# A change to a kernel

A Trainium2 kernel in raw Bass. Each change is traced through the code before it is run; then its result is given, and at the end why.

## The inputs

From the reference program:

~~~python
kernel_name = 'mk_flamingo_gated_d2_seqx_r4_1784e0'
~~~

The reference program's inputs, by name, type and shape:

~~~text
x: float32 [4, 512, 512]
itok_BxS_13_99985: int32 [4, 512]
ctx_2048: float32 [4, 512, 512]
g_xattn: float32 [2]
g_ffn: float32 [2]
L0_ffn_w_gate: float32 [2048, 512]
L0_ffn_w_up: float32 [2048, 512]
L0_ffn_w_down: float32 [512, 2048]
L1_xattn_gamma: float32 []
L1_ffn_gate_w: float32 [512, 64]
L1_ffn_bias: float32 [64]
L1_ffn_w_gate: float32 [64, 512, 192]
L1_ffn_w_up: float32 [64, 512, 192]
L1_ffn_w_down: float32 [64, 192, 512]
L1_ffn_ws_gate: float32 [512, 192]
L1_ffn_ws_up: float32 [512, 192]
L1_ffn_ws_down: float32 [192, 512]
~~~

## The kernel

This version passes the check below. Parts that the changes do not touch are left out, as marked.

~~~python
from contextlib import ExitStack, contextmanager
import numpy as np
import concourse.bass as bass
from concourse import mybir
F32 = mybir.dt.float32
BF16 = mybir.dt.bfloat16
FP8 = mybir.dt.float8e4
F32R = mybir.dt.float32r
I32 = mybir.dt.int32
I16 = mybir.dt.int16
ALU = mybir.AluOpType
ACT = mybir.ActivationFunctionType
AX = mybir.AxisListType
P = 128
D = 512
B, S = 4, 512
T = B * S
NT = T // P
KD = D // P
EPS = 1e-5
VOCAB = 25000
E0 = 4
SLOTS = NT + E0 - 1
# ... lines 24 to 26 left out
BLK = 32
# ... lines 28 to 43 left out
ROWS = T + CAP
RW = D + E1
def need(eng, sem, value):
    if isinstance(value, int) and value <= 0:
        return
    eng.wait_ge(sem, value)
# ... lines 50 to 52 left out
    def __init__(self, eng, sem, done=0):
        self.eng, self.sem, self.fixed = eng, sem, done
        self.turn, self.per = None, 0
    def link(self, ins, plain=False):
        ins.then_inc(self.sem, 1)
        self.fixed += 1
        self.eng.wait_ge(self.sem, self.fixed if self.turn is None else self.turn * self.per + self.fixed)
        if plain:
            stand(self.eng)
        return ins
# ... lines 63 to 71 left out
def build(nc, x, ids, ctx, g_xattn, g_ffn, w_gate, w_up, w_down, gamma, gate_w, bias,
# ... lines 73 to 77 left out
    gain = nc.dram_tensor("gain", [T + SLOTS * P, D], F32, kind="Internal").ap()
    rows = nc.dram_tensor("rows", [ROWS, RW], F32, kind="Internal").ap()
    odd_sum = nc.dram_tensor("odd_sum", [ROWS, D], F32, kind="Internal").ap()
    with ExitStack() as st:
        def sb(name, shape, dt=F32):
            return st.enter_context(nc.sbuf_tensor(name, shape, dt))
        def sem(name):
            return st.enter_context(nc.semaphore(name))
# ... lines 86 to 91 left out
        X = sb("X", [P, NT, D])
        CT = sb("CT", [P, B, KD, S])
        SLAB = sb("SLAB", [P, 48 * 256])
# ... lines 95 to 99 left out
        neg_half = sb("neg_half", [P, 1])
# ... lines 101 to 122 left out
        x_in = sem("x_in")
        ids_in, g_in = sem("ids_in"), sem("g_in")
# ... lines 125 to 136 left out
        y_stored = [sem(f"y_stored{r}") for r in range(2)]
# ... lines 138 to 194 left out
        gain_v = gain[0:T, :].rearrange("(i p) d -> p i d", p=P)
        PARTS = ((0, 1), (1, 4), (4, 8), (8, NT))
        def blocks(a, n=BLK):
            return a.rearrange("p (b n) -> p b n", n=n)
        def spread(a, n=BLK):
            return a.unsqueeze(2).to_broadcast([a.shape[0], a.shape[1], n])
# ... lines 201 to 204 left out
        def live(i, shift, low=0, high=NT):
            return not isinstance(i, int) or low <= i + shift < high
        yg_in = [sem(f"yg_in{r}") for r in range(4)]
        x1_ready, rstd1_ready, hinv_ready, hy_ready, hc_ready, qh_ready = (
            sem(n) for n in ("x1_ready", "rstd1_ready", "hinv_ready", "hy_ready", "hc_ready", "qh_ready"))
        hn_ready = sem("hn_ready")
# ... lines 211 to 216 left out
        NBH, NBI = D // BLK, HI // BLK
        hn = arena(2 * D).rearrange("p (r d) -> p r d", r=2)
        hy = arena(D)
        hmax = arena(NBH)
        hm = arena(2 * NBH).rearrange("p (r n) -> p r n", r=2)
        hinv = arena(NBH)
        hc = arena(D // 4, FP8)
        qh = arena(D, BF16).rearrange("p (r d) -> p r d", r=2)
# ... lines 225 to 243 left out
        AHEAD = 4
        R1 = 8
        st1 = arena(R1 * 6).rearrange("p (r n) -> p r n", r=R1)
        mv1 = arena(R1 * 2).rearrange("p (r n) -> p r n", r=R1)
        rs1 = arena(R1 * 2).rearrange("p (r n) -> p r n", r=R1)
# ... lines 249 to 257 left out
        stats3_ready, rstd3_ready, zero2_set, spare_stored, sw_in, bias_in = (
            sem(n) for n in ("stats3_ready", "rstd3_ready", "zero2_set", "spare_stored", "sw_in", "bias_in"))
# ... lines 260 to 265 left out
        pv_done, x_added, x3_ready = (sem(n) for n in ("pv_done", "x_added", "x3_ready"))
# ... lines 267 to 281 left out
        zero2 = arena(RW)
# ... lines 283 to 294 left out
        PW = 7
# ... lines 296 to 314 left out
        def load_pair(sp, t, read=None, used_up=None):
            gate_up, down = spots[t % PW]
            for n in range(2):
                need(sp, read, 2 * (t - PW) + n + 1)
                for g, view in enumerate((ew_gate_v, ew_up_v)):
                    dst = gate_up[:, KD * F1 * (2 * n + g):KD * F1 * (2 * n + g + 1)]
                    sp.dma_start(dst, view[:, 2 * t + n, :]).then_inc(ew_in[t % PW][0], 16)
            need(sp, used_up, t - PW + 1)
            sp.dma_start(down, ew_down_v[:, t, :]).then_inc(ew_in[t % PW][0], 16)
        def row_deviations(pool, own, g):
            four = slice(4 * g, 4 * g + 4)
            pool.wait_ge(stats3_ready, g + 1)
            own.link(pool.tensor_scalar(rstd[:, four], mv[:, four, 1], EPS, None, ALU.add))
            pool.tensor_tensor(rstd[:, four], rstd[:, four], neg_half[:, 0:1].to_broadcast([P, 4]), ALU.pow).then_inc(rstd3_ready, 1)
        xn_ready, xn_turned, xnt_out = (sem(n) for n in ("xn_ready", "xn_turned", "xnt_out"))
        xn_stored, XN0 = k_in, 16 * NT // 4
        lg_done, lg_out, lg_turned, score_ready = sem("lg_done"), sem("lg_out"), sem("lg_turned"), sem("score_ready")
# ... lines 332 to 340 stand in the diff
        GEC = GROUPS + TOPG
        used[0] = 0
        scores_sb = arena(NE).rearrange("p (i e) -> p i e", e=E1)
# ... lines 344 to 353 left out
        sh = arena(KD * D).rearrange("p (n d) -> p n d", n=KD)
        hs = [ct_flat[:, 2 * T + NE:2 * T + NE + SW], ct_flat[:, 3 * T + NE:3 * T + NE + SW]]
# ... lines 356 to 362 left out
        keys = xnb.rearrange("p r d -> p (r d)")[:, 0:T // 2]
        sc_b = ct_flat[:, 0:NE].rearrange("p (i e) -> p i e", e=E1)
        tmp = ct_flat[:, NE:2 * NE].rearrange("p (i e) -> p i e", e=E1)
        lgb = ct_flat[:, 2 * T - 2 * D:2 * T].rearrange("p (r d) -> p r d", r=2)
        both = ct_flat[0:CAP, T:T + 2 * E1].rearrange("p (h e) -> p h e", h=2)
        list_c = ct_flat[0:CAP, T + 2 * E1:T + 3 * E1]
        selw = ct_flat[:, 2 * T:2 * T + NE].rearrange("p (i e) -> p i e", e=E1)
        keyt_flat = ct_flat[:, 3 * T:3 * T + NE]
        keyt = keyt_flat.rearrange("p (n h e) -> p h n e", h=2, e=E1)
        half_lists = ct_flat[:, NE:NE + CAP]
        emp = ct_flat[0:CAP, T + 3 * E1:T + 5 * E1].rearrange("p (n e) -> p n e", n=2)
# ... lines 374 to 379 stand in the diff
            return 2 * g + m + 1
        TURN = (0, 1, 4, 5)
        def rest_of(a):
# ... lines 383 to 385 left out
        GR, OR, PAIRS = 8, 6, E1 // 2
        g_in6 = [sem(f"gathered{r}") for r in range(GR)]
        added = [sem("even_added"), sem("odd_added")]
# ... lines 389 to 401 stand in the diff
        sg = arena(2 * F1).rearrange("p (r f) -> p r f", r=2)
        h6 = arena(4 * F1).rearrange("p (r n f) -> p r n f", r=2, n=2)
        assert used[0] <= SHARED
# ... lines 405 to 408 left out
        def gate_up_of(e):
            return spots[e // 2 % PW][0][:, 2 * KD * F1 * (e % 2):2 * KD * F1 * (e % 2 + 1)].rearrange("p (n k f) -> p n k f", n=2, k=KD)
        def down_of(t):
            return spots[t % PW][1].rearrange("p (m d) -> p m d", m=3)
        with nc.Block() as block:
            @block.sync
            def _(sp):
# ... lines 416 to 420 left out
                sp.dma_start(idi[0:NT, :], ids_v).then_inc(ids_in, 16)
                for b in range(B):
                    sp.dma_start(X[:, 4 * b:4 * b + 4, :], ctx_v[:, 4 * b:4 * b + 4, :]).then_inc(c_in[b], 16)
                load_w(0)
                sp.dma_start(gates[:, 0:2], g_xattn.rearrange("(a n) -> a n", a=1).to_broadcast([P, 2])).then_inc(g_in, 16)
                sp.dma_start(gates[:, 2:4], g_ffn.rearrange("(a n) -> a n", a=1).to_broadcast([P, 2])).then_inc(g_in, 16)
                sp.dma_start(gam[:, :], gamma.rearrange("(a n) -> a n", a=1).to_broadcast([P, 1])).then_inc(g_in, 16)
                sp.wait_ge(h_in[0], 16)
                load_w(1)
                for j in range(SLOTS):
                    if j in TILED and tile_at(j) + 2 < NT:
                        load_w(tile_at(j) + 2)
# ... lines 433 to 438 stand in the diff
                    sp.wait_ge(halves_in[h], HALVES0 + 16 * i)
                    sp.dma_start_transpose(IT[:, HI * h:HI * (h + 1)].rearrange("p (k s) -> p k s", s=P),
                                           qi[:, i % 2, h, :]).then_inc(halves_in[h], 16)
                def turn_q(i):
                    sp.wait_ge(qh_ready, i + 1)
                    need(sp, gu_done, 4 * i - 4)
                    sp.wait_ge(queries_in, QUERIES0 + 16 * (i - 1))
                    sp.dma_start_transpose(QT[:, i % 2, :].rearrange("p (k s) -> p k s", s=P), qh[:, i % 2, :]).then_inc(queries_in, 16)
                for i in range(NT):
                    if i:
                        turn_i(i - 1, 0)
                        turn_i(i - 1, 1)
                    if i + 1 < NT:
                        turn_q(i + 1)
                sp.wait_ge(iy_ready, 2 * NT - 2)
                for i in range(4):
                    sp.dma_start(keys4[:, i, :], ctx_v[:, i, :]).then_inc(k_in[i], 16)
                sp.wait_ge(gu_done, 4 * NT)
                sp.wait_ge(down_done, NT)
                for t in range(2):
                    load_pair(sp, t)
# ... lines 460 to 463 left out
                sp.dma_start(biasb, bias.rearrange("(a n) -> a n", a=1).to_broadcast([P, E1])).then_inc(bias_in, 16)
# ... lines 465 to 467 left out
                for h in range(2):
                    sp.dma_start(wsd[h * FR:(h + 1) * FR, 1, :], sw_down[P:F1, :]).then_inc(sw_in, 16)
                sp.wait_ge(zero2_set, 1)
# ... lines 471 to 508 stand in the diff
                own.link(pool.memset(ident[:, :], 0.0))
                own.link(pool.affine_select(out=ident[:, :], in_=ident[:, :], compare_op=ALU.not_equal, fill=1.0,
# ... lines 511 to 516 left out
                pool.memset(neg_half[:, :], -0.5).then_inc(made, 1)
# ... lines 518 to 525 left out
                def gather(j):
                    need(pool, h_turned, j - HR + 1)
                    pool.indirect_dma_start(hin[:, j % HR, :], None, x_rows,
                                            bass.IndirectOffsetOnAxis(ap=token[:, j:j + 1], axis=0)).then_inc(h_in[j % HR], 16)
                def deviation(j):
                    r = j % 4
                    pool.wait_ge(h_stats, j + 1)
                    own.link(pool.tensor_scalar(hrs[:, r, 0:1], hmv[:, r, 1:2], EPS, None, ALU.add))
                    own.link(pool.tensor_tensor(hrs[:, r, 0:1], hrs[:, r, 0:1], neg_half[:, 0:1], ALU.pow))
                    pool.tensor_scalar(hrs[:, r, 1:2], hmv[:, r, 0:1], hrs[:, r, 0:1], -1.0, ALU.mult, ALU.mult).then_inc(h_rstd, 1)
                def normal(n):
                    pool.wait_ge(winv_ready, n + 1)
                    need(pool, wu_ready, n - 1)
                    pool.tensor_tensor(blocks(wy[:, n % 2, :]), blocks(wraw[:, n % 2, :]), spread(winv[:, n % 4, :]),
                                       ALU.mult).then_inc(wy_ready, 1)
# ... lines 541 to 547 left out
                def scatter(j):
# ... lines 549 to 551 left out
                    pool.indirect_dma_start(gain, bass.IndirectOffsetOnAxis(ap=target[:, j:j + 1], axis=0),
                                            ysb[:, j % 2, :], None).then_inc(y_stored[j % 2], 16)
                for j in range(SLOTS):
# ... lines 555 to 562 left out
                    if j + HR < SLOTS:
                        gather(j + HR)
                for n in REST[1:]:
                    normal(n)
                scatter(SLOTS - 1)
# ... lines 568 to 574 stand in the diff
                    if i < AHEAD:
                        pool.wait_ge(x1_ready, i + n)
                    else:
                        pool.wait_ge(entered, ENTERED0 + i + n - AHEAD)
                    need(pool, hn_ready, i + n - R1)
                    own.link(pool.tensor_scalar(rs1[:, r:r + n, 0], mv1[:, r:r + n, 1], EPS, None, ALU.add))
                    own.link(pool.tensor_tensor(rs1[:, r:r + n, 0], rs1[:, r:r + n, 0], neg_half[:, 0:1].to_broadcast([P, n]), ALU.pow))
                def offset_x(i, n):
                    r = i % R1
                    own.link(pool.tensor_tensor(rs1[:, r:r + n, 1], mv1[:, r:r + n, 0], rs1[:, r:r + n, 0], ALU.mult))
                    pool.tensor_scalar(rs1[:, r:r + n, 1], rs1[:, r:r + n, 1], -1.0, None, ALU.mult).then_inc(rstd1_ready, 1)
                def normal_h(i):
                    pool.wait_ge(hinv_ready, i + 1)
                    need(pool, hc_ready, i)
                    pool.tensor_tensor(blocks(hy), blocks(hn[:, i % 2, :]), spread(hinv), ALU.mult).then_inc(hy_ready, 1)
                def back_h(i, par):
                    pool.wait_ge(hc_ready, i + 1)
                    if i == 2:
                        pool.wait_ge(qh_turned, 1)
                    elif i > 2:
                        pool.wait_ge(queries_in, QUERIES0 + 16 * (i - 2))
                    pool.tensor_tensor(blocks(qh[:, par, :]), blocks(hc), spread(hm[:, par, :]), ALU.mult).then_inc(qh_ready, 1)
                def normal_i(i, h, par):
                    pool.wait_ge(iinv_ready, i * 2 + (h + 1))
                    need(pool, ic_ready, i * 2 + (h - 1))
                    pool.tensor_tensor(blocks(iy[:, h, :]), blocks(inter[:, par, h, :]), spread(iinv[:, h, :]),
                                       ALU.mult).then_inc(iy_ready, 1)
                def back_i(i, h, par):
                    pool.wait_ge(ic_ready, i * 2 + (h + 1))
                    if i >= 2:
# ... lines 605 to 615 stand in the diff
                def step(i, par):
                    if live(i, -1):
                        back_i(i - 1, 1, 1 - par)
                    if live(i, 1):
                        back_h(i + 1, 1 - par)
                    if i % 2 and i + AHEAD < NT:
                        deviation_x(i + AHEAD - 1, 2)
                        offset_x(i + AHEAD - 1, 2)
                    if live(i, 0):
                        normal_i(i, 0, par)
                    if live(i, 2):
                        normal_h(i + 2)
# ... lines 628 to 633 left out
                def query_deviations(g):
# ... lines 635 to 638 left out
                    own.link(pool.tensor_scalar(rstd[:, tiles], mv[:, tiles, 1], EPS, None, ALU.add))
                    own.link(pool.tensor_tensor(rstd[:, tiles], rstd[:, tiles],
                                                neg_half[:, 0:1].to_broadcast([P, 4]), ALU.pow))
                    pool.tensor_scalar(rstd[:, tiles], rstd[:, tiles], SCALE, None, ALU.mult).then_inc(rstd2_ready, 1)
# ... lines 643 to 646 left out
                for s in range(STEPS4):
# ... lines 648 to 650 left out
                    for h in range(2):
                        last = pool.tensor_tensor(prob[s % 4][:, h, :], prob[s % 4][:, h, :],
                                                  rec[:, s % 4, h:h + 1].to_broadcast([P, D]), ALU.mult)
                    last.then_inc(p_ready, 1)
                    if s == 0:
                        pool.memset(zero2, 0.0).then_inc(zero2_set, 1)
# ... lines 657 to 659 left out
                own.link(pool.iota(keyi, pattern=[[-P, NT]], base=T, channel_multiplier=-1))
                own.link(pool.iota(rowi, pattern=[[0, 1]], base=T, channel_multiplier=1))
# ... lines 662 to 666 left out
                def shared_product(g):
                    for m in range(2):
                        pool.wait_ge(ssil_ready, up_count(g, m))
                        pool.wait_ge(ub_ready, up_count(g, m))
# ... lines 671 to 684 stand in the diff
                    pool.indirect_dma_start(xg[0:CAP, e % GR, :], None, rows,
                                            bass.IndirectOffsetOnAxis(ap=idx[0:CAP, e:e + 1], axis=0)).then_inc(g_in6[e % GR], 16)
                def add(e):
                    need(pool, added[e % 2], e // 2 * 16)
                    pool.wait_ge(o_ready, e + 1)
                    pool.indirect_dma_start((out, odd_sum)[e % 2], bass.IndirectOffsetOnAxis(ap=idx[0:CAP, e:e + 1], axis=0),
                                            ob[0:CAP, e % OR, :], None, compute_op=ALU.add).then_inc(added[e % 2], 16)
                pool.wait_ge(idx_ready, 1)
# ... lines 693 to 710 stand in the diff
                    add(e)
                    if e + GR + 2 < E1:
                        gather(e + GR + 2)
# ... lines 714 to 724 stand in the diff
                own.link(dve.memset(scan[:, :, 0:PAD, :], 0.0))
                dve.wait_ge(ids_in, 16)
                dve.tensor_copy(idf[0:NT, :], idi[0:NT, :]).then_inc(idf_ready, 1)
                dve.wait_ge(id_turned, 1)
                own.link(dve.tensor_copy(tid, bank(0)[:, 0:NT]))
                for n, low in enumerate(BOUNDS):
                    own.link(dve.tensor_scalar(ge[:, n, :], tid, float(low), None, ALU.is_ge))
                own.link(dve.tensor_scalar(hot[:, :, 0], tid, float(BOUNDS[0]), None, ALU.is_lt))
                own.link(dve.tensor_tensor(hot[:, :, 1], ge[:, 0, :], ge[:, 1, :], ALU.subtract))
                own.link(dve.tensor_tensor(hot[:, :, 2], ge[:, 1, :], ge[:, 2, :], ALU.subtract))
                dve.tensor_copy(hot[:, :, 3], ge[:, 2, :]).then_inc(hot_ready, 1)
                dve.wait_ge(iota_set, 3)
                own.link(dve.tensor_scalar(cnt[:, 12:12 + SLOTS + 1], iota_f[:, 0:SLOTS + 1], float(P), None, ALU.mult))
# ... lines 738 to 741 left out
                while stride < NT:
                    own.link(dve.tensor_tensor(scan[:, 1 - a, PAD:], scan[:, a, PAD:], scan[:, a, PAD - stride:PAD + NT - stride], ALU.add))
# ... lines 744 to 746 left out
                own.link(dve.tensor_tensor(cmp, total.unsqueeze(2).to_broadcast([P, E0, NT]),
                                           cnt[:, 12:12 + NT].unsqueeze(1).to_broadcast([P, E0, NT]), ALU.is_gt))
# ... lines 749 to 767 left out
                dve.tensor_tensor(picks[:, :, 1, :], at_tile, iota_f[:, 0:NT].unsqueeze(2).to_broadcast([P, NT, SLOTS]),
                                  ALU.mult).then_inc(picks_ready, 1)
# ... lines 770 to 777 left out
                dve.scalar_tensor_tensor(out=token, in0=cnt[:, 64:64 + SLOTS], scalar=float(P), in1=bank(3)[:, 0:SLOTS],
                                         op0=ALU.mult, op1=ALU.add).then_inc(token_ready, 1)
# ... lines 780 to 784 left out
                dve.tensor_tensor(target, pads[:, 0, :], token, ALU.add).then_inc(target_ready, 1)
# ... lines 786 to 790 left out
                def scales(n):
# ... lines 792 to 795 left out
                    dve.tensor_scalar(winv[:, n % 4, :].bitcast(I16), wm[:, n % 4, :, 0].bitcast(I16), -1.0, float(254 << 7),
                                      ALU.mult, ALU.add).then_inc(winv_ready, 1)
                def push(n):
                    dve.wait_ge(ws_ready, n + 1)
                    dve.scalar_tensor_tensor(out=wu, in0=ws[:, n % 2, :], scalar=W_BASE, in1=wy[:, n % 2, :],
                                             op0=ALU.add, op1=ALU.add).then_inc(wu_ready, 1)
                def pull(n):
                    dve.wait_ge(wu_ready, n + 1)
                    dve.scalar_tensor_tensor(out=wc[:, n % 2, :], in0=ws[:, n % 2, :], scalar=W_BASE, in1=wu,
                                             op0=ALU.add, op1=ALU.subtract).then_inc(wc_ready, 1)
# ... lines 806 to 809 left out
                    dve.tensor_tensor(twos(wq[:, n % 2, :]), twos(wc[:, n % 2, :]),
                                      wm[:, n % 4].unsqueeze(2).to_broadcast([P, NB3, BLK // 2, 2]), ALU.mult).then_inc(wq_ready, 1)
                def twos(a):
                    return a.rearrange("p (b n two) -> p b n two", n=BLK // 2, two=2)
                def measure(j):
# ... lines 815 to 817 left out
                    dve.bn_aggr(hmv[:, j % 4, :], hst[:, j % 4, :]).then_inc(h_stats, 1)
                def product(j):
                    dve.wait_ge(sil_ready, j + 1)
                    need(dve, a_turned, j - 1)
                    dve.tensor_tensor(prod[:, j % 2, :], sil[:, j % 2, :], bank(2 + j % 2), ALU.mult).then_inc(a_ready, 1)
# ... lines 823 to 851 left out
                def enter(i):
                    dve.wait_ge(yg_in[next(n for n, (low, high) in enumerate(PARTS) if low <= i < high)], 16)
                    own.link(dve.bn_stats(st1[:, i % R1, :], X[:, i, :]))
                    dve.bn_aggr(mv1[:, i % R1, :], st1[:, i % R1, :]).then_inc(x1_ready, 1)
                def measure_h(i, par):
                    dve.wait_ge(hn_ready, i + 1)
                    need(dve, hy_ready, i)
                    need(dve, qh_ready, i - 1)
                    own.link(dve.tensor_reduce(hmax, blocks(hn[:, par, :]), AX.X, ALU.max, apply_absolute_value=True))
                    own.link(dve.tensor_tensor(hm[:, par, :].bitcast(I32), hmax.bitcast(I32), mask_c[:, 0:NBH], ALU.bitwise_and))
                    dve.tensor_tensor(hinv.bitcast(I32), inv_c[:, 0:NBH], hm[:, par, :].bitcast(I32), ALU.subtract).then_inc(hinv_ready, 1)
                def cast_h(i):
                    dve.wait_ge(hy_ready, i + 1)
                    need(dve, qh_ready, i)
                    dve.scalar_tensor_tensor(out=hc, in0=hy, scalar=A_TOP, in1=floor_c.to_broadcast([P, D]),
                                             op0=ALU.min, op1=ALU.max, saturate=False).then_inc(hc_ready, 1)
                def product_i(i, c, par):
# ... lines 869 to 871 left out
                    dve.tensor_tensor(inter[:, par, c // 2, (c % 2) * D:(c % 2 + 1) * D], gsil[:, c % 2, :], bank(2 + c % 2),
                                      ALU.mult).then_inc(inter_ready, 1)
                def measure_i(i, h, par):
# ... lines 875 to 877 left out
                    own.link(dve.tensor_reduce(imax, blocks(inter[:, par, h, :]), AX.X, ALU.max, apply_absolute_value=True))
                    own.link(dve.tensor_tensor(im[:, par, h, :].bitcast(I32), imax.bitcast(I32), mask_c, ALU.bitwise_and))
                    dve.tensor_tensor(iinv[:, h, :].bitcast(I32), inv_c, im[:, par, h, :].bitcast(I32), ALU.subtract).then_inc(iinv_ready, 1)
                def cast_i(i, h):
                    dve.wait_ge(iy_ready, i * 2 + (h + 1))
                    need(dve, iq_ready, i * 2 + (h - 1))
                    dve.scalar_tensor_tensor(out=ic[:, h, :], in0=iy[:, h, :], scalar=A_TOP, in1=floor_c.to_broadcast([P, HI]),
                                             op0=ALU.min, op1=ALU.max, saturate=False).then_inc(ic_ready, 1)
                def leave(i):
                    dve.wait_ge(down_done, i + 1)
                    dve.scalar_tensor_tensor(out=X[:, i, :], in0=bank(7), scalar=tgate[:, 5:6], in1=X[:, i, :],
                                             op0=ALU.mult, op1=ALU.add).then_inc(down_read, 1)
                def measure_x(i):
                    dve.wait_ge(down_read, i + 1)
                    own.link(dve.bn_stats(stats[:, i, :], X[:, i, :]))
                    last = dve.bn_aggr(mv[:, i, :], stats[:, i, :])
                    last.then_inc(x2_ready, 1)
                dve.wait_ge(y_out, SLOTS)
# ... lines 896 to 906 stand in the diff
                    dve.tensor_scalar(qn[:, i % 2, :], X[:, i, :], mv[:, i, 0:1], rstd[:, i:i + 1],
                                      ALU.subtract, ALU.mult).then_inc(q_ready, 1)
                def largest(s):
                    dve.wait_ge(s_done, s + 1)
                    need(dve, e_ready, s - 3)
                    dve.tensor_reduce(nmax[:, s % 4, :], bank(2 * (s % 2), 2).rearrange("p (h d) -> p h d", h=2), AX.X, ALU.max,
# ... lines 913 to 924 left out
                def leave_v(i):
                    dve.wait_ge(pv_done, i + 1)
                    dve.scalar_tensor_tensor(out=X[:, i, :], in0=bank(VBANK), scalar=tgate[:, 4:5], in1=X[:, i, :],
                                             op0=ALU.mult, op1=ALU.add).then_inc(x_added, 1)
                def measured(i):
                    dve.wait_ge(x_added, i + 1)
                    dve.bn_stats(stats[:, i, :], X[:, i, :]).then_inc(x3_ready, 1)
# ... lines 932 to 971 left out
                def row(i):
# ... lines 973 to 977 left out
                    dve.tensor_scalar(xnb[:, i % 8, :], X[:, i, :], mv[:, i, 0:1], rstd[:, i:i + 1],
                                      ALU.subtract, ALU.mult).then_inc(xn_ready, 1)
# ... lines 980 to 983 left out
                for g in range(1, GROUPS4):
                    if g == GROUPS4 - 2:
                        dve.wait_ge(p_turned, 2 * STEPS4)
                        dve.wait_ge(spare_stored, 64)
# ... lines 988 to 1025 left out
                def route(h):
# ... lines 1027 to 1030 left out
                    high, low = most[:, 0:half // 2], most[:, half // 2:half]
# ... lines 1032 to 1063 left out
                    dve.scalar_tensor_tensor(out=keyt[:, h], in0=ext[:, tiles, 0:E1], scalar=-1.5 * BIG, in1=spread(keyc[:, tiles], E1),
                                             op0=ALU.is_le, op1=ALU.mult).then_inc(key_ready, 1)
                def weights(h):
# ... lines 1067 to 1072 left out
                    dve.tensor_tensor(selw[:, tiles], selw[:, tiles], spread(rsum[:, tiles], E1), ALU.mult).then_inc(rw_ready, 1)
# ... lines 1074 to 1089 left out
                own.link(dve.scalar_tensor_tensor(out=list_c, in0=both[:, 0, :], scalar=0.0, in1=bank(7)[0:CAP, 2 * E1:3 * E1],
                                                  op0=ALU.is_equal, op1=ALU.mult))
                own.link(dve.tensor_tensor(list_c, list_c, both[:, 0, :], ALU.add))
                dve.tensor_scalar(emp[:, 0, :], list_c, 0.0, None, ALU.is_equal)
                own.link(dve.tensor_scalar(emp[:, 1, :], list_c, -1.0, float(T), ALU.mult, ALU.add))
                own.link(dve.scalar_tensor_tensor(out=emp[:, 0, :], in0=emp[:, 0, :], scalar=rowf[0:CAP, 0:1],
                                                  in1=emp[:, 1, :], op0=ALU.mult, op1=ALU.add))
                dve.tensor_copy(idx[0:CAP, :], emp[:, 0, :]).then_inc(idx_ready, 1)
                def hidden(e):
# ... lines 1099 to 1102 left out
                    dve.scalar_tensor_tensor(out=h6[0:CAP, t % 2, e % 2, :], in0=bank(2 + e % 2)[0:CAP, F1:2 * F1],
                                             scalar=xg[0:CAP, e % GR, D + e:D + e + 1], in1=sg[0:CAP, e % 2, :],
                                             op0=ALU.mult, op1=ALU.mult).then_inc(h6_ready, 1)
                def hidden_columns(t):
                    dve.wait_ge(h6_turned, t + 1)
                    need(dve, y6_done, t - 1)
                    dve.tensor_copy(hT6[:, t % 2].rearrange("p m c -> p (m c)"), bank(6 + t % 2)[:, 0:3 * CAP]).then_inc(ht6_out, 1)
                def result(e):
                    dve.wait_ge(y6_done, e // 2 + 1)
                    need(dve, added[e % 2], ((e - OR) // 2 + 1) * 16)
# ... lines 1113 to 1119 stand in the diff
                        hidden(2 * t + 2)
                    hidden_columns(t)
                    if t + 1 < PAIRS:
                        hidden(2 * t + 3)
                    result(2 * t)
                    result(2 * t + 1)
                dve.wait_ge(ssil_ready, up_count(GCH - 1, 0))
                dve.tensor_tensor(hs_l[:, 0:D], ssil_l[:, 0:D], bank(1), ALU.mult).then_inc(hs_ready, 1)
# ... lines 1128 to 1134 stand in the diff
                                             op0=ALU.mult, op1=ALU.add).then_inc(sh_ready, 1)
            @block.tensor
            def _(pe):
                def turn_ctx(t):
                    pe.wait_ge(c_in[t // 4], 16)
                    need(pe, ct_out, t - 1)
                    for k in range(KD):
                        last = pe.transpose(bank(4 + t % 2)[:, k * P:(k + 1) * P], X[:, t, k * P:(k + 1) * P], ident[:, :])
# ... lines 1143 to 1219 left out
                def turn_q(i, par):
                    pe.wait_ge(qh_ready, i + 1)
# ... lines 1222 to 1358 left out
                def shared_up(g, m):
                    if g > 0:
                        pe.wait_ge(ssil_ready, up_count(g - 1, m))
                        pe.wait_ge(ub_ready, up_count(g - 1, m))
                    for n in ((0, 2), (1,))[m]:
                        last = hidden_product(pe, (bank(0), bank(6), bank(1)), wsgu, n, lambda k: XG[:, g, k, :])
                    last.then_inc(sgu_done, 1)
                def shared_down(g, two, into, product):
                    pe.wait_ge(hs_ready, 2 * g + 2)
                    for n in range(2):
                        pe.matmul(bank(into[n]), product[:, (2 * two + n) * P:(2 * two + n + 1) * P], wsd[:, 0, :], start=True, stop=False)
                    for n in range(2):
                        rows_n = slice(n * FR, (n + 1) * FR)
                        pe.matmul(bank(into[n]), rest_of(product)[rows_n, two, :], wsd[rows_n, 1, :],
                                  start=False, stop=True).then_inc(sd_done, 1)
# ... lines 1374 to 1408 left out
                def turn_rows(e, k):
                    if k == 0:
                        pe.wait_ge(g_in6[e % GR], 16 * (e // GR) + 16)
# ... lines 1412 to 1422 left out
                def gate_up6(e, turned=None, hidden_of=None):
                    pe.wait_ge(bt_out, e + 1)
                    landed, behind = ew_in[e // 2 % PW]
                    pe.wait_ge(landed, behind + 80 * (e // 2 // PW + 1))
                    need(pe, h6_ready, e - 1)
                    if e < 2:
                        pe.wait_ge(sh_ready, NS)
# ... lines 1430 to 1438 left out
                def down6(t):
                    pe.wait_ge(ht6_out, t + 1)
                    need(pe, o_ready, 2 * t)
                    if t == 0:
                        pe.wait_ge(sh_ready, NS)
# ... lines 1444 to 1448 left out
                    last.then_inc(y6_done, 1)
                pe.wait_ge(ub_ready, up_count(GCH - 2, 0))
# ... lines 1451 to 1467 left out
                pe.wait_ge(ht6_out, PAIRS)
# ... lines 1469 to 1474 left out
            def _(act):
# ... lines 1476 to 1480 left out
                def normal_h(j):
                    r = j % 4
                    act.wait_ge(h_rstd, j + 1)
                    act.activation(hin[:, j % HR, :], hin[:, j % HR, :], ACT.Identity, scale=hrs[:, r, 0:1], bias=hrs[:, r, 1:2]).then_inc(h_ready, 1)
# ... lines 1485 to 1512 left out
                act.wait_ge(g_in, 48)
# ... lines 1514 to 1540 left out
                def normalise_h(i):
                    act.wait_ge(rstd1_ready, deviations_for(i))
                    need(act, hy_ready, i - 1)
                    act.activation(hn[:, i % 2, :], X[:, i, :], ACT.Identity, scale=rs1[:, i % R1, 0:1],
                                   bias=rs1[:, i % R1, 1:2]).then_inc(hn_ready, 1)
                def qt(i, par):
                    act.wait_ge(qh_turned, i + 1)
                    need(act, gu_done, i * 4 - 4)
                    act.activation(QT[:, par, :], bank(5).bitcast(BF16)[:, 0:D], ACT.Copy).then_inc(qt_out, 1)
# ... lines 1550 to 1561 left out
                def enter(i):
                    act.wait_ge(yg_in[next(n for n, (low, high) in enumerate(PARTS) if low <= i < high)], 16)
                    if i >= R1:
                        act.wait_ge(rstd1_ready, deviations_for(i - R1))
                    act.wait_ge(entered, ENTERED0 + i - AHEAD)
                    act.wait_ge(x2_measured, X20 + max(0, i - AHEAD - 3))
                    mean_and_variance(X[:, i, :], mv1[:, i % R1, :]).then_inc(entered, 1)
                def measure_x(i):
                    act.wait_ge(down_read, i + 1)
                    act.wait_ge(x2_measured, X20 + i)
                    act.wait_ge(entered, ENTERED0 + min(i + 4, NT - AHEAD))
                    mean_and_variance(X[:, i, :], mv[:, i, :]).then_inc(x2_measured, 1)
                def step(i, par):
                    silu_g(i, 0)
                    if live(i, 2):
                        normalise_h(i + 2)
# ... lines 1578 to 1580 left out
                    if live(i, -3):
                        measure_x(i - 3)
                    if i == 0:
# ... lines 1584 to 1592 stand in the diff
                    act.wait_ge(max_ready, s + 1)
                    need(act, p_turned, 2 * (s - 4) + 2)
                    need(act, rec_ready, s - 3)
# ... lines 1596 to 1613 left out
                act.activation(rsum[:, 0:1], neg_half[:, 0:1], ACT.Sigmoid)
                def columns_out(low, high):
                    for i in range(low, high):
# ... lines 1617 to 1633 left out
                def shared_hidden(g, m):
                    act.wait_ge(sgu_done, up_count(g, m))
                    if g > 0:
                        act.wait_ge(hs_ready, up_count(g - 1, m))
                    if m == 0:
                        act.activation(ssil[:, 0:D], bank(0), ACT.Silu).then_inc(ssil_ready, 1)
                        act.activation(ub[:, 0:D], bank(1), ACT.Copy).then_inc(ub_ready, 1)
                    else:
                        for odd in range(2):
                            last = act.activation(rest_of(ssil)[odd * FR:(odd + 1) * FR], tiles_of(bank(6)[0:FR, :], odd), ACT.Silu)
                        last.then_inc(ssil_ready, 1)
                        for odd in range(2):
                            last = act.activation(rest_of(ub)[odd * FR:(odd + 1) * FR], tiles_of(bank(6)[FR:2 * FR, :], odd), ACT.Copy)
                        last.then_inc(ub_ready, 1)
                def shared_out(g):
# ... lines 1649 to 1655 stand in the diff
                    act.activation(keys[:, h * D:(h + 1) * D], bank(2 + h), ACT.Copy).then_inc(key_out, 1)
                shared_hidden(0, 0)
                shared_hidden(0, 1)
# ... lines 1659 to 1684 left out
                act.wait_ge(sgu_done, up_count(GCH - 1, 0))
                act.activation(ssil_l[:, 0:D], bank(0), ACT.Silu).then_inc(ssil_ready, 1)
                act.wait_ge(sgu_done, up_count(GCH - 1, 1))
                for odd in range(2):
                    last = act.activation(rest_of(ssil_l)[odd * FR:(odd + 1) * FR], tiles_of(bank(6)[0:FR, :], odd), ACT.Silu)
                last.then_inc(ssil_ready, 1)
# ... lines 1691 to 1693 left out
                last.then_inc(ub_ready, 1)
# ... lines 1695 to 1710 left out
~~~

## The check

Each version is built for the chip and then run in the instruction-level simulator with its race detector on. The run must end, and the outputs must be finite and agree with the reference within bounds. A version can fail by a data race, a semaphore race, a deadlock, NaN or inf, wrong values, a read of memory that it has not written, or a refusal by the build. The simulator fills memory that was never written with NaN and refuses most reads of bytes that still belong to an earlier tile.

## Change 1, to the kernel above

~~~diff
--- before.py
+++ after.py
@@ -332,9 +332,10 @@
         rw_ready, rw_stored, key_ready, key_turned, key_out = (
             sem(n) for n in ("rw_ready", "rw_stored", "key_ready", "key_turned", "key_out"))
         list_ready, list_turned, idx_ready, iota2_set = sem("list_ready"), sem("list_turned"), sem("idx_ready"), sem("iota2_set")
-        sgu_done, ssil_ready, ub_ready, hs_ready, sd_done, sh_ready, acc_ready = (
-            sem(n) for n in ("sgu_done", "ssil_ready", "ub_ready", "hs_ready", "sd_done", "sh_ready", "acc_ready"))
-        acc_stored = [sem(f"acc_stored{r}") for r in range(3)]
+        sgu_done, ssil_ready, ub_ready, hs_ready, sd_done, sh_ready = (
+            sem(n) for n in ("sgu_done", "ssil_ready", "ub_ready", "hs_ready", "sd_done", "sh_ready"))
+        x_stored, STORED0 = ids_in, 16
+        sh_stored = [sem(f"sh_stored{r}") for r in range(KD)]
         BIG = 1e30
         NE = NT * E1
         SEC = E1 + 2
@@ -374,6 +375,7 @@
         XG = xnt_flat.rearrange("p (g k s) -> p g k s", g=B, k=KD)
         out_v = out[0:T, :].rearrange("(i p) d -> p i d", p=P)
         rows_v = rows[0:T, :].rearrange("(i p) d -> p i d", p=P)
+        odd_v = odd_sum[0:T, :].rearrange("(i p) d -> p i d", p=P)
         GCH = T // D
         NS = NT - KD
         def up_count(g, m):
@@ -389,13 +391,15 @@
         row_turned, bt_out, gu6_done, sil6_ready, h6_ready, h6_turned, ht6_out, y6_done, o_ready, merged = (
             sem(n) for n in ("row_turned", "bt_out", "gu6_done", "sil6_ready", "h6_ready", "h6_turned", "ht6_out", "y6_done",
                              "o_ready", "merged"))
-        odd_in, shared_added = sem("odd_in"), sem("shared_added")
+        odd_in, shared_stored = sem("odd_in"), sem("shared_stored")
+        even_in, EVEN0 = g_in, 48
         used[0] = 0
         xg = arena(GR * RW).rearrange("p (r d) -> p r d", r=GR)
         assert used[0] <= ROUTE
         used[0] = 0
         ssil_l, ub_l, hs_l = arena(SW), arena(D // 2), arena(SW)
         odd_l = SLAB[:, 0:KD * D].rearrange("p (n d) -> p n d", n=KD)
+        even_l = SLAB[:, KD * D:2 * KD * D].rearrange("p (n d) -> p n d", n=KD)
         assert used[0] <= ROUTE
         used[0] = ROUTE
         bT = arena(2 * KD * CAP).rearrange("p (r k c) -> p r k c", r=2, k=KD)
@@ -433,6 +437,9 @@
                     if 1 <= j <= NT // 2:
                         need(sp, c_turned, NT)
                         sp.dma_start(X[:, 2 * j - 2:2 * j, :], x_v[:, 2 * j - 2:2 * j, :]).then_inc(x_in, 16)
+                sp.wait_ge(y_stored[0], 16 * ((SLOTS + 1) // 2))
+                sp.wait_ge(y_stored[1], 16 * (SLOTS // 2))
+                sp.dma_start(hn[:, 1, :], gain_v[:, 0, :]).then_inc(yg_in[0], 16)
                 def turn_i(i, h):
                     sp.wait_ge(iq_ready, 2 * i + h + 1)
                     need(sp, down_done, i)
@@ -471,38 +478,41 @@
                 sp.dma_start(rows[T:ROWS, :], zero2[0:CAP, :]).then_inc(spare_stored, 16)
                 sp.dma_start(out[T:ROWS, :], zero2[0:CAP, 0:D]).then_inc(spare_stored, 16)
                 sp.dma_start(odd_sum[T:ROWS, :], zero2[0:CAP, 0:D]).then_inc(spare_stored, 16)
-                sp.dma_start(odd_sum[0:T, :].rearrange("(i p) d -> p i d", p=P),
-                             zero2[:, 0:D].unsqueeze(1).to_broadcast([P, NT, D])).then_inc(spare_stored, 16)
+                sp.dma_start(odd_sum[NS * P:T, :].rearrange("(i p) d -> p i d", p=P),
+                             zero2[:, 0:D].unsqueeze(1).to_broadcast([P, KD, D])).then_inc(spare_stored, 16)
                 sp.wait_ge(spare_stored, 64)
                 for t in range(NT // 2):
                     sp.wait_ge(xn_ready, 2 * t + 2)
                     r = 2 * (t % 4)
                     sp.dma_start(rows_v[:, 2 * t:2 * t + 2, 0:D], xnb[:, r:r + 2, :]).then_inc(xn_stored[t % 4], 16)
-                for i in range(NS, NT):
-                    sp.dma_start(out_v[:, i, :], X[:, i, :]).then_inc(acc_stored[2], 16)
+                    sp.wait_ge(x_added, 2 * t + 2)
+                    sp.dma_start(out_v[:, 2 * t:2 * t + 2, :], X[:, 2 * t:2 * t + 2, :]).then_inc(x_stored, 16)
+                sp.wait_ge(x_stored, STORED0 + 16 * NT // 2)
+                load_pair(sp, 2)
+                load_pair(sp, 3)
                 sp.wait_ge(rw_ready, 2)
                 sp.dma_start(rows_v[:, :, D:RW], selw).then_inc(rw_stored, 16)
                 for i in range(NS):
-                    sp.wait_ge(acc_ready, i + 1)
-                    sp.dma_start(out_v[:, i, :], X[:, i, :]).then_inc(acc_stored[(i + 4) // 8], 16)
+                    sp.wait_ge(sh_ready, i + 1)
+                    sp.dma_start(odd_v[:, i, :], sh[:, i % KD, :]).then_inc(sh_stored[i % KD], 16)
                     if i == 3:
-                        sp.wait_ge(acc_stored[0], 64)
-                        load_pair(sp, 2)
                         sp.wait_ge(sgu_done, 2 * (GCH - 1))
                         load_pair(sp, 4)
-                    if i == NS - 1:
-                        sp.wait_ge(acc_stored[1], 128)
-                        load_pair(sp, 3)
                 sp.wait_ge(idx_ready, 1)
                 sp.wait_ge(rw_stored, 16)
                 sp.wait_ge(sd_done, NS)
-                sp.wait_ge(acc_stored[2], 64)
                 sp.wait_ge(g_in6[GR - 1], 16)
                 for t in range(5, PAIRS):
                     load_pair(sp, t, gu6_done, y6_done)
                 sp.wait_ge(gu6_done, 2 * (PAIRS // PW * PW) + 2)
+                sp.wait_ge(y6_done, PAIRS // PW * PW + 1)
+                sp.wait_ge(added[0], 16 * PAIRS)
+                sp.dma_start(even_l, out[NS * P:T, :].rearrange("(n p) d -> p n d", p=P)).then_inc(even_in, 16)
                 sp.wait_ge(added[1], 16 * PAIRS)
                 sp.dma_start(odd_l, odd_sum[NS * P:T, :].rearrange("(n p) d -> p n d", p=P)).then_inc(odd_in, 16)
+                for n in range(KD):
+                    sp.wait_ge(sh_ready, NS + n + 1)
+                    sp.dma_start(out_v[:, NS + n, :], odd_l[:, n, :]).then_inc(shared_stored, 16)
             @block.gpsimd
             def _(pool):
                 own = steps(pool, "pool")
@@ -568,7 +578,7 @@
                 pool.wait_ge(x_in, 16 * (NT // 2))
                 pool.wait_ge(y_stored[0], 16 * ((SLOTS + 1) // 2))
                 pool.wait_ge(y_stored[1], 16 * (SLOTS // 2))
-                for n, (low, high) in enumerate(PARTS):
+                for n, (low, high) in enumerate(PARTS[1:], 1):
                     pool.dma_start(X[:, low:high, :], gain_v[:, low:high, :], accum_op=ALU.add).then_inc(yg_in[n], 16)
                 def deviation_x(i, n):
                     r = i % R1
@@ -605,11 +615,11 @@
                         pool.wait_ge(halves_in[h], HALVES0 + 16 * (i - 1))
                     pool.tensor_tensor(blocks(qi[:, par, h, :]), blocks(ic[:, h, :]), spread(im[:, par, h, :]),
                                        ALU.mult).then_inc(iq_ready, 1)
-                for i in range(2):
-                    deviation_x(i, 1)
-                    offset_x(i, 1)
-                normal_h(0)
-                back_h(0, 0)
+                pool.wait_ge(x1_ready, 1)
+                own.link(pool.tensor_scalar(rs1[:, 0, 0:1], mv1[:, 0, 1:2], EPS, None, ALU.add))
+                pool.tensor_tensor(rs1[:, 0, 0:1], rs1[:, 0, 0:1], neg_half[:, 0:1], ALU.pow).then_inc(rstd1_ready, 1)
+                deviation_x(1, 1)
+                offset_x(1, 1)
                 deviation_x(2, 2)
                 offset_x(2, 2)
                 normal_h(1)
@@ -671,14 +681,8 @@
                         need(pool, sd_done, g * 4 - 4)
                         cols = (slice(0, D), slice(D, SW))[m]
                         pool.tensor_tensor(hs[g % 2][:, cols], ssil[:, cols], ub[:, cols], ALU.mult).then_inc(hs_ready, 1)
-                def into_x(i):
-                    pool.wait_ge(sh_ready, i + 1)
-                    pool.tensor_tensor(X[:, i, :], X[:, i, :], sh[:, i % KD, :], ALU.add).then_inc(acc_ready, 1)
-                shared_product(0)
-                for g in range(GCH - 2):
-                    shared_product(g + 1)
-                    for i in range(4 * g, 4 * g + 4):
-                        into_x(i)
+                for g in range(GCH - 1):
+                    shared_product(g)
                 def gather(e):
                     need(pool, row_turned, e - GR + 1)
                     need(pool, h6_ready, e - GR + 1)
@@ -693,18 +697,11 @@
                 pool.wait_ge(rw_stored, 16)
                 for r in range(4):
                     pool.wait_ge(xn_stored[r], XN0 + 16 * NT // 8)
-                gather(0)
-                gather(1)
-                into_x(NS - 4)
-                into_x(NS - 3)
-                gather(2)
-                gather(3)
-                into_x(NS - 2)
-                into_x(NS - 1)
-                for e in range(4, GR):
+                for e in range(GR):
                     gather(e)
-                for r in range(3):
-                    pool.wait_ge(acc_stored[r], (64, 128, 64)[r])
+                pool.wait_ge(x_stored, STORED0 + 16 * NT // 2)
+                for r in range(KD):
+                    pool.wait_ge(sh_stored[r], 16 * NS // KD)
                 for e in range(GR, GR + 2):
                     gather(e)
                 for e in range(E1):
@@ -714,11 +711,8 @@
                 for n in range(2):
                     pool.wait_ge(added[n], 16 * PAIRS)
                 pool.dma_start(out[0:NS * P, :], odd_sum[0:NS * P, :], accum_op=ALU.add, max_dma_last_dim=4 * 4 * D).then_inc(merged, 16)
-                for n in range(0, KD, 2):
-                    pool.wait_ge(sh_ready, NS + n + 2)
-                    pool.dma_start(out_v[:, NS + n:NS + n + 2, :], odd_l[:, n:n + 2, :], accum_op=ALU.add).then_inc(shared_added, 16)
                 pool.wait_ge(merged, 16)
-                pool.wait_ge(shared_added, 16 * KD // 2)
+                pool.wait_ge(shared_stored, 16 * KD)
             @block.vector
             def _(dve):
                 own = steps(dve, "dve")
@@ -896,11 +890,27 @@
                 own.link(dve.memset(mask_c, EXP_MASK))
                 own.link(dve.memset(inv_c, int(MX_INV)))
                 own.link(dve.memset(floor_c, -A_TOP))
-                for i in range(AHEAD):
-                    enter(i)
-                for i in range(2):
-                    measure_h(i, i)
-                    cast_h(i)
+                def first_tile():
+                    dve.wait_ge(yg_in[0], 16)
+                    dve.wait_ge(x_in, 16 * (NT // 2))
+                    own.link(dve.tensor_tensor(X[:, 0, :], X[:, 0, :], hn[:, 1, :], ALU.add))
+                    own.link(dve.bn_stats(st1[:, 0, :], X[:, 0, :]))
+                    dve.bn_aggr(mv1[:, 0, :], st1[:, 0, :]).then_inc(x1_ready, 1)
+                    dve.wait_ge(x1_ready, 1)
+                    dve.wait_ge(rstd1_ready, 1)
+                    dve.tensor_scalar(hn[:, 0, :], X[:, 0, :], mv1[:, 0, 0:1], rs1[:, 0, 0:1], ALU.subtract, ALU.mult).then_inc(hn_ready, 1)
+                    measure_h(0, 0)
+                    dve.wait_ge(hinv_ready, 1)
+                    dve.tensor_tensor(blocks(hy), blocks(hn[:, 0, :]), spread(hinv), ALU.mult).then_inc(hy_ready, 1)
+                    cast_h(0)
+                    dve.wait_ge(hc_ready, 1)
+                    dve.tensor_tensor(blocks(qh[:, 0, :]), blocks(hc), spread(hm[:, 0, :]), ALU.mult).then_inc(qh_ready, 1)
+                first_tile()
+                enter(1)
+                enter(2)
+                measure_h(1, 1)
+                enter(3)
+                cast_h(1)
                 def queries(i):
                     dve.wait_ge(rstd2_ready, i // 4 + 1)
                     need(dve, s_done, CH * (i - 1))
@@ -1113,7 +1123,8 @@
                     dve.tensor_copy(ob[0:CAP, e % OR, :], bank(4 + e % 2)[0:CAP, :]).then_inc(o_ready, 1)
                 hidden(0)
                 hidden(1)
-                dve.wait_ge(acc_ready, NS)
+                for r in range(KD):
+                    dve.wait_ge(sh_stored[r], 16 * NS // KD)
                 dve.wait_ge(sd_done, NS)
                 for t in range(PAIRS):
                     if t + 1 < PAIRS:
@@ -1128,7 +1139,9 @@
                 dve.wait_ge(ssil_ready, up_count(GCH - 1, 1))
                 dve.wait_ge(ub_ready, 2 * GCH - 1)
                 dve.tensor_tensor(hs_l[:, D:SW], ssil_l[:, D:SW], ub_l, ALU.mult).then_inc(hs_ready, 1)
+                dve.wait_ge(even_in, EVEN0 + 16)
                 dve.wait_ge(odd_in, 16)
+                own.link(dve.tensor_tensor(odd_l, odd_l, even_l, ALU.add))
                 for n in range(KD):
                     dve.wait_ge(sd_done, NS + n + 1)
                     dve.scalar_tensor_tensor(out=odd_l[:, n, :], in0=bank((2, 3, 4, 5)[n]), scalar=tgate[:, 3:4], in1=odd_l[:, n, :],
@@ -1584,9 +1597,8 @@
                         enter(AHEAD)
                     if live(i, AHEAD + 1):
                         enter(i + AHEAD + 1)
-                normalise_h(0)
+                qt(0, 0)
                 normalise_h(1)
-                qt(0, 0)
                 for i in range(NT):
                     step(i, i % 2)
                 def exps(s):
@@ -1649,7 +1661,7 @@
                     for n in range(4):
                         i = 4 * g + n
                         act.wait_ge(sd_done, i + 1)
-                        need(act, acc_ready, i - 3)
+                        need(act, sh_stored[n], 16 * g)
                         act.activation(sh[:, n, :], bank((4, 5, 2, 3)[n]), ACT.Copy, scale=tgate[:, 3:4]).then_inc(sh_ready, 1)
                 def keys_out(h):
                     act.wait_ge(key_turned, h + 1)
~~~

### Trace

1. The hunks, in order.
- Semaphores: `acc_ready` and `acc_stored` (3) go. `x_stored` becomes `ids_in` with base 16, and `sh_stored` (4) appears.
- `odd_v`, `even_l` (SLAB[2048:4096]), `even_in` (`g_in`, base 48) and `shared_stored` are added; `shared_added` goes.
- sp: gain tile 0 goes to `hn[:, 1, :]`. X is stored to `out` early, pairs 2 and 3 load earlier, `sh` is stored to `odd_sum`, and the final four tiles are written from `odd_l`.
- pool: accumulates only `PARTS[1:]`. The tile 0 chain shrinks to a deviation. `into_x` goes, and the gathers are no longer interleaved.
- dve: `first_tile`, a new enter/measure order, `sh_stored` waits, and an `odd_l + even_l` add.
- act: `normalise_h(0)` goes, `qt(0, 0)` comes first, and `sh` reuse waits on `sh_stored[n]`.

2. Is tile 0's input complete? `yg_in[0]` reaches 16 from one DMA, issued after `y_stored` is 160 and 144 (SLOTS = 19: ten even, nine odd). The scatters into `gain` have landed by then. `first_tile` also waits `x_in` 128, all eight X loads. The add, `bn_stats` and `bn_aggr` are separated by links and `x1_ready` 1.

3. Do DVE and pool meet on `rs1`? Pool waits `x1_ready` 1, links the add and increments `rstd1_ready` with the pow. DVE waits 1 and reads `rs1[:,0,0:1]`. `rs1[:,0,1]` stays unwritten, but its reader, `normalise_h(0)`, is gone; slot 0 is next filled for tile 8 by `offset_x`. The formula (x - mean) * rstd equals the old scale and bias form.

4. Can ACT overwrite `hn[:, 1, :]` while DVE reads it? `normalise_h(1)` waits `rstd1_ready` at `deviations_for(1)`, whose body is not printed. Even a value of 1 suffices, since that increment follows `x1_ready` 1, after the linked add. For the statistics of tile 1 the count must be 2, as with the same increments before the change.

5. Shared increments on `hn_ready`, `hy_ready`, `hc_ready` and `qh_ready`: can tile 1 meet a wait for tile 0? Pool's `deviation_x(1, 1)` waits `x1_ready` 2, from `enter(1)`, which DVE issues after `first_tile`. Before that DVE has waited `hn_ready` 1 (in `measure_h(0)`), `hinv_ready` 1, `hy_ready` 1 (in `cast_h(0)`) and `hc_ready` 1. For `qh_ready`, pool's `back_h(1)` waits `hc_ready` 2, from `cast_h(1)`, which has `need(dve, qh_ready, 1)`. So each count is ordered.

6. Cycle at the start? DVE runs enter(1), enter(2), then measure_h(1) waiting `hn_ready` 2. ACT needs `qt(0,0)` first, which needs PE to turn qh 0, available after `first_tile`; then `rstd1_ready` 2, which pool gives after `x1_ready` 2. DVE then runs enter(3) for `x1_ready` 4. Pool passes `deviation_x(2, 2)`, runs `normal_h(1)`, and cast_h(1) gets `hy_ready` 2. It moves.

7. Does the new early DMA into `hn[:, 1, :]` hit an older tenant of that arena? The previous first write, ACT's `normalise_h(1)`, stood behind DVE's `enter(1)` through `x1_ready` and `rstd1_ready`; now SP relies on `y_stored` alone. The arena base before `hn` is in left-out lines. Undecided on the printed text, so a risk rather than a finding.

8. The reused semaphores. `ids_in` holds 16 from the ids; DVE's wait for 16 is long past when `x_added` 2 permits the first X store. Eight stores give 16 + 128 = 144 = `STORED0 + 16 * NT // 2`, a full total, so no partial completion can satisfy it. `g_in` holds 48, then 64.

9. Pairs 2 and 3 land partly where X lies, judging by the old `acc_stored` waits. Readers of X: the `out` stores (closed by 144), and `row(i)`, closed by `sp.wait_ge(xn_ready, 2 * t + 2)` up to 16. `leave_v` and `measured` precede `row`. The rest of pair 2 needs a look: F1 = 192 makes 3072 + 1536 = 4608 columns a pair; two pairs fill 9216 of SLAB's 12288, leaving exactly 3072 for pair 2's gate/up, with 1536 down columns in X tiles 0 to 2. Pair 3 would cover X tiles 3 to 11, which matches the old waits. The spots lines are not printed, yet nothing points at a buffer alive after all `xn_ready`.

10. Gathers 4 to 7 now precede the end of `sh`. Does `xg` overlap `sh`? `xg` ends at or below ROUTE; bT, `sg` and `h6` start at ROUTE and end by SHARED. DVE's `hidden(0)` wrote `sg` before waiting `acc_ready` in the passing version, while `sh` was live, so `sh` appears to lie beyond SHARED. The interleaving looks like scheduling only.

11. `sh` reuse. For g = 1, ACT needs `sh_stored[n]` 16; for g = 2, 32. SP stores i = 0..3, then waits `sgu_done` 6 before storing i = 4..7. Does `sgu_done` 6 need group 2's `shared_out`? PE's `shared_up(2, m)` needs `ssil_ready` and `ub_ready` of group 1, and at most `shared_out(1)` stands before those, which needs only stores 0..3. No cycle there.

12. A second loop: SP waits `rw_ready` 2 before any `sh` store, and ACT's `shared_out(1)` now depends on those stores. Formerly ACT depended only on pool. If DVE's `weights(1)` needed an ACT step behind `shared_out(1)`, it would hang. The printed parts show `rw_ready` incremented at the end of `weights(h)`, from `selw` and `rsum`; the key counts belong to the lists. The order in the left-out lines decides it. No printed line makes a cycle.

13. Arithmetic of the outputs. Rows below NS*P = 1536: `out` = X + even, `odd_sum` = shared + odd, merged once. Rows above: `out` = X + even, `odd_sum` = zero + odd, both loaded, added, and the gated shared term added. Nothing is lost or doubled. Pool waits `x_stored` 144 and each `sh_stored` 48 before any add; `spare_stored` 64 precedes the X stores on SP. SP issues the tail stores after `sh_ready` 13..16, to rows disjoint from the merge; pool waits `shared_stored` 64.

14. `even_l` overlaps weight spots. SP waits `added[0]` at 16*PAIRS; the last even result needed `y6_done` PAIRS, so all of PE's weight reads are over. The DVE add has both inputs in SBUF from partition 0, fp32, and is linked before its readers. The Trainium skill's page "DMA: Bandwidth & Descriptors" says a DMA reading earlier DMA data must wait on its full completion count; the `added` waits do that.

15. Removed waits before pairs 5 and up: `acc_stored[2]` 64 protected X tiles 12 to 15; `x_stored` 144 now covers them. DVE's `acc_ready` is replaced by `sh_stored` 48 on all four before `result` writes `ob`. Semaphore count: five out, five in.

16. No printed fault. The riskiest new accesses are the `hn[:, 1, :]` load, closed towards its reader and next writer by `yg_in[0]` and `rstd1_ready`, and the `rw_ready` to `sh_stored` chain. The remaining doubt lies in left-out lines: an arena overlap (race) or a cycle. A pass is expected.

Verdict before the run: it passes the check (chance of passing: 75 in 100).

### Result

The version passed the check. It also gave the right result on a Trainium2 chip.

## Why change 1 passed

A near version deadlocked:

~~~text
DeadlockException: Deadlock detected!
simulate(): machine quiescent with 26 timeline(s) still parked — deadlock:
  core 0 I-1021: parked on SemWait { wait: SyncWait { sync_type: semaphore, id: 156, ant_name: Some("x1_ready"), wait_mode: sem_ge_imm, wait_value: Some(1), wait_reg: None }, receive_overhead_ns: 35 }
  core 0 I-10923: parked on SemWait { wait: SyncWait { sync_type: semaphore, id: 163, ant_name: Some("qh_turned"), wait_mode: sem_ge_imm, wait_value: Some(1), wait_reg: None }, receive_overhead_ns: 8 }
[cut]
~~~

From that version to this one:

~~~diff
--- before.py
+++ after.py
@@ -438,4 +438,7 @@
                         need(sp, c_turned, NT)
                         sp.dma_start(X[:, 2 * j - 2:2 * j, :], x_v[:, 2 * j - 2:2 * j, :]).then_inc(x_in, 16)
+                sp.wait_ge(y_stored[0], 16 * ((SLOTS + 1) // 2))
+                sp.wait_ge(y_stored[1], 16 * (SLOTS // 2))
+                sp.dma_start(hn[:, 1, :], gain_v[:, 0, :]).then_inc(yg_in[0], 16)
                 def turn_i(i, h):
                     sp.wait_ge(iq_ready, 2 * i + h + 1)
@@ -455,7 +458,4 @@
                     if i + 1 < NT:
                         turn_q(i + 1)
-                sp.wait_ge(y_stored[0], 16 * ((SLOTS + 1) // 2))
-                sp.wait_ge(y_stored[1], 16 * (SLOTS // 2))
-                sp.dma_start(hn[:, 1, :], gain_v[:, 0, :]).then_inc(yg_in[0], 16)
                 sp.wait_ge(iy_ready, 2 * NT - 2)
                 for i in range(4):
~~~

The place most likely to break is the start of the tile loop. SP issues its instructions in program order. Its first entry to the loop calls `turn_q(1)`, which waits `qh_ready` 2. That needs `back_h(1, ...)` after `cast_h(1)`, which DVE reaches only after `first_tile()`. `first_tile()` begins with `dve.wait_ge(yg_in[0], 16)`, and the only increment is on the load of `hn[:, 1, :]`.

This version issues that load before the `turn_i`/`turn_q` loop. Its two `y_stored` waits (160 and 144) depend on scatters whose weight loads SP has already issued, so no cycle closes.

The near version put the same three lines after the loop. SP would stop at `turn_q(1)`, DVE at `yg_in[0]`. The message shows the rest: I-1021 on `x1_ready` 1, likely Pool's new `pool.wait_ge(x1_ready, 1)`, and I-10923 on `qh_turned` 1, likely ACT's `qt(0, 0)`. The SP and DVE waits are in the part cut off, so those two are read from the code. The rule comes from the code: a load must stand, on its in-order queue, before any wait that depends on its data.

The trace in hindsight. The forecast was right, but step 6 ruled out a start-up cycle by looking only at DVE, ACT, PE and Pool. It left out SP, whose order is what the near version breaks. Step 2 named the load and its `y_stored` waits but not its place before the loop.

Step 14 is false in "all of PE's weight reads are over": only expert weight reads are. The last `shared_down` waits `hs_ready` 8, which DVE gives after its last `result`, and then reads `wsd`.

Step 10 is false in "DVE's `hidden(0)` wrote `sg`": the printed instruction of `hidden` writes `h6` and reads `sg`. `h6` lies in the same stretch of the arena, so the step's inference about `sh` can rest on that write instead.

Steps 7, 9, 10 and 12 rested on left-out lines. The pass settles for the simulated run that no race or hang arose there, and the chip run gave the right result; neither prints the layout.

To carry over. When a load moves to another engine's in-order queue, list every wait ahead of it on that queue and check that none needs the loaded data.
